# A change to a kernel

A Trainium2 kernel in raw Bass. Each change is traced through the code before it is run; then its result is given, and at the end why.

## The inputs

From the reference program:

~~~python
kernel_name = 'mk_seq_postln_d2_jaxref_r8_9c2f17'
~~~

The reference program's inputs, by name, type and shape:

~~~text
L0_attn_hidden_states: float32 [4, 512, 256]
L0_attn_Wq: float32 [2048, 256]
L0_attn_bq: float32 [2048]
L0_attn_Wk: float32 [512, 256]
L0_attn_bk: float32 [512]
L0_attn_Wv: float32 [512, 256]
L0_attn_bv: float32 [512]
L0_attn_Wo: float32 [256, 2048]
L0_ffn_select_weight: float32 [8, 256, 8]
L0_ffn_select_mean_diff: float32 [8, 256]
L0_ffn_imp_center: float32 [8]
L0_ffn_imp_slope: float32 [8]
L0_ffn_lora_update: float32 [8, 256, 8]
L0_ffn_lora_degen: float32 [8, 256, 8]
L0_ffn_bias_w: float32 [8, 256]
L0_ffn_debias_w: float32 [8, 256]
L1_attn_Wq: float32 [256, 256]
L1_attn_Wk: float32 [256, 256]
L1_attn_Wv: float32 [256, 256]
L1_attn_Wo: float32 [256, 256]
L1_attn_bo: float32 [256]
L1_ffn_G: float32 [256, 8]
L1_ffn_gate_w: float32 [8, 32, 256]
L1_ffn_up_w: float32 [8, 32, 256]
L1_ffn_down_w: float32 [8, 256, 32]
L1_ffn_lora_A: float32 [8, 16, 256]
L1_ffn_lora_B: float32 [8, 256, 16]
~~~

## The kernel

This version passes the check below. Parts that the changes do not touch are left out, as marked.

~~~python
from contextlib import ExitStack
import concourse.bass as bass
from concourse import mybir
F32 = mybir.dt.float32
F32R = mybir.dt.float32r
ALU = mybir.AluOpType
ACT = mybir.ActivationFunctionType
AX = mybir.AxisListType
P = 128
B, T, D = 4, 512, 256
KD = D // P
NT = T // P
# ... lines 13 to 27 left out
H1, DH1 = 16, 16
SCALE1 = DH1 ** -0.5
ROWS_S = 3 * DH1
HI_HI, LO_HI, HI_LO = slice(0, 2 * DH1, 2), slice(1, 2 * DH1, 2), slice(2 * DH1, 3 * DH1)
# ... lines 32 to 35 left out
SLOTS = 8
# ... lines 37 to 50 left out
def at_least(eng, sem, value):
    if not isinstance(value, int) or value > 0:
        eng.wait_ge(sem, value)
# ... lines 54 to 56 left out
    def __init__(self, eng, sem, each, b, n=0):
        self.eng, self.sem, self.base, self.n = eng, sem, each * b, n
# ... lines 59 to 77 left out
def layer0_attention(nc, a, kept, ctx):
    with ExitStack() as memory:
        def sb(name, shape, dt=F32):
            return memory.enter_context(nc.sbuf_tensor(name, [P] + shape, dt))
        def ps(name):
            return memory.enter_context(nc.psum_tensor(name, [P, 512], F32))
        def sem(name):
            return ctx.enter_context(nc.semaphore(name))
# ... lines 86 to 580 left out
                scale(b, 4)
                invert(b, 1)
                scaled_lo(b, 4)
                for n in range(5, H0):
                    scale(b, n)
                    if n % 2 == 1 and n > 5:
                        scaled_lo(b, n - 1)
                    if n == 5:
                        parts(b, 1)
                    if n in (6, 8, 10, 12):
                        map_lo(b, 4 + (n - 6) // 2)
                    if n in (9, 11) and more:
                        split_x(b + 1, (n - 9) // 2)
                    beside("project", n)
            dve.wait_ge(wk_in, 16)
            for k in range(KD):
                dve.tensor_copy(wkv_hi[:, k, 0:512], raw_k[:, k, :]).then_inc(wk_hi_ready, 1)
            for k in range(KD):
                split_x(0, k)
                split_keys(k)
            split_values()
            dve.wait_ge(kv_bias_in, 32)
            body(0, False, True)
            with dve.Fori(1, B - 1) as b:
                body(b, True, True)
            body(B - 1, True, False, beside)
            return residual, residual_stats, residual_merge
        first = First()
        first.sync, first.gpsimd, first.tensor, first.scalar, first.vector = sync, gpsimd, tensor, scalar, vector
        first.y_done, first.q_done, first.scaled, first.v_ready, first.sk_ready, first.zk_ready = y_done, q_done, scaled, v_ready, sk_ready, zk_ready
        first.kvT_done, first.sk_sum_step, first.xT_lo_ready, first.m_lo_ready = kvT_done, sk_sum_step, xT_lo_ready, m_lo_ready
        first.den_ready, first.res_ready, first.res_kept, first.stats_ready = den_ready, res_ready, res_kept, stats_ready
        return first
def by_tile(x):
    return x[:, :].rearrange("p (t o) -> p t o", o=1)
def over_last(x, n):
    return x.rearrange("p (a o) -> p a o", o=1).broadcast_to([x.shape[0], x.shape[1], n])
def over_tiles(x):
    return x.rearrange("p (o n) -> p o n", o=1).broadcast_to([P, NT, x.shape[1]])
def update_attention_experts(nc, a, kept, out, first):
    with ExitStack() as ctx:
        def sb(name, shape, dt=F32, parts=P):
            return ctx.enter_context(nc.sbuf_tensor(name, [parts] + shape, dt))
        def sem(name):
            return ctx.enter_context(nc.semaphore(name))
        xs, stats = kept.xs, kept.stats
        ident, ones, fw, md, slope, center, rank = kept.consts.values()
        fprod, fconst, down0, bo = kept.fprod, kept.fconst, kept.down0, kept.bo
        wqkv_hi, wqkv_lo = kept.wqkv_hi, kept.wqkv_lo
        wo = sb("wo1", [2, D])
        win_hi, win_lo = sb("win_hi", [KD, W1], F32R), sb("win_lo", [KD, W1], F32R)
        down1 = sb("down1", [3, D])
        half, ones_row, ones_row_ready = kept.half, kept.ones_row, sem("ones_row_ready")
        rstd1, xf, ssq, pr, gt, gmax, kmax, keep = kept.rstd1, kept.xf, kept.ssq, kept.pr, kept.gt, kept.gmax, kept.kmax, kept.keep
        hm, hmT, x1T, squared = kept.hm, kept.hmT, kept.x1T, kept.squared
        x2T_hi, x2T_lo, qk_hi, qk_lo = kept.x2T_hi, kept.x2T_lo, kept.qk_hi, kept.qk_lo
        qs, ks = kept.qs, kept.ks
        v = sb("v1", [2, NT, H1, 32])
        nmax = sb("nmax", [4, NT, 4])
        nmax_parts = sb("nmax_parts", [NT, 8], F32R)
        sh = sb("sh", [T], F32R, parts=8)
        probs = kept.shared
        raw = probs[:, :, :].rearrange("p s n -> p (s n)")
        ctT, rsum, cx = sb("ctT", [T]), sb("rsum", [NT, 4]), sb("cx", [NT, D])
        xk = sb("xk", [2, NT, D])
        x3T_hi, x3T_lo = sb("x3T_hi", [KD, T], F32R), sb("x3T_lo", [KD, T], F32R)
        th, sg, uw = sb("th", [2, E1 * F1]), sb("sg", [E1 * F1]), sb("uw", [E1 * F1])
        hid = sb("hid", [NT, 3 * P])
        turned = sb("turned", [3, T])
        hidT = turned
        lgT = turned[0:E1, KD, :]
        pr2 = x1T[:, 0, 0:NT * E0 * S0].rearrange("p (t n) -> p t n", t=NT)
        rt = {n: sb(f"rt_{n}", [NT, E1]) for n in (
            "rel", "e", "sc", "eq1", "key1", "pick1", "less", "eq2", "key2", "pick2", "both", "w", "wh")}
        rm = {n: sb(f"rm_{n}", [NT]) for n in ("max", "sum", "rsum", "max1", "kmax1", "max2", "kmax2")}
        ln = {i: {"bn": sb(f"ln{i}_bn", [NT, 6]), "tmp": sb(f"ln{i}_tmp", [NT, 3]), "mean_neg": sb(f"ln{i}_mean_neg", [NT]), "shift": sb(f"ln{i}_shift", [NT]), "var": sb(f"ln{i}_var", [NT]),
                  "rstd": sb(f"ln{i}_rstd", [NT])} for i in (3, 4)}
        ln[2] = kept.ln2
        side = [ctx.enter_context(nc.psum_tensor(f"side{i}", [P, 512], F32)) for i in range(2)]
        side_k = [x[:, :].rearrange("p (k n) -> p k n", k=KD) for x in side]
        side_t = side_k
        bank_s = [ctx.enter_context(nc.psum_tensor(f"bank_s{i}", [P, 512], F32)) for i in range(2)]
        bank_st = [ctx.enter_context(nc.psum_tensor(f"bank_st{i}", [P, 512], F32)) for i in range(2)]
        bank_c = ctx.enter_context(nc.psum_tensor("bank_c", [P, 512], F32))
        bank_t = ctx.enter_context(nc.psum_tensor("bank_t", [P, 512], F32))
        banks = {0: side[0], 1: side[1], "n": bank_st[1], "t": bank_t}
        def selection(b, i):
            return "n" if b == 0 else i
        def update_home(b):
            return 0 if b < 2 else "t"
        def by_k(home):
            return banks[home][:, :].rearrange("p (k n) -> p k n", k=KD)
        def score_bank(b, u):
            return (bank_s + bank_st)[u % 4] if b == 0 and u < 4 * LEAD else bank_s[u % 2]
        last_banks = ((side[1], side[0]), (bank_s[0], bank_s[1]), (bank_st[0], bank_st[1]), (bank_c, bank_t))
        tile_banks = tuple(bank[:, 0:D] for bank in bank_s + bank_st)
        def half_tiles(i):
            return slice(2 * i, 2 * i + 2)
        def half_tokens(i):
            return slice(2 * P * i, 2 * P * (i + 1))
        wo_in, raw_in = sem("wo1_in"), kept.raw_in
        w_hi_ready, w_lo_ready = sem("w1_hi_ready"), sem("w1_lo_ready")
        half_ready, zeros_ready, v_ones_ready, k_ones_in = sem("half_ready"), sem("zeros_ready"), sem("v_ones_ready"), [sem("k_ones_in0"), sem("k_ones_in1")]
        fprod_ready, fsum_done, fconst_ready = sem("fprod_ready"), sem("fsum_done"), sem("fconst_ready")
        rstd1_ready, x1_ready = sem("rstd1_ready"), sem("x1_ready")
        x1T_done, x1T_ready, ssq_ready = sem("x1T_done"), sem("x1T_ready"), sem("ssq_ready")
        pr_done, pr_ready, gate_step, zc_ready, ge_ready, gate_ready, hm_ready = (
            sem("pr_done"), sem("pr_ready"), sem("gate_step"), sem("zc_ready"), sem("ge_ready"), sem("gate_ready"), sem("hm_ready"))
        hmT_done, hmT_ready, up_done, r2_ready = sem("hmT_done"), sem("hmT_ready"), sem("up_done"), sem("r2_ready")
        bn_ready, merge_step, var_ready, rstd_ready, shift_ready, x_ready = (
            {i: sem(f"ln{i}_{n}_ready") for i in (2, 3, 4)} for n in ("bn", "merge", "var", "rstd", "shift", "x"))
        x2T_done, x2T_hi_ready, x2T_lo_ready, x2_kept = sem("x2T_done"), sem("x2T_hi_ready"), sem("x2T_lo_ready"), sem("x2_kept")
        qk_done, qk_hi_ready, qk_lo_ready = sem("qk_done"), sem("qk_hi_ready"), sem("qk_lo_ready")
        stack_in = [sem("stack_in0"), sem("stack_in1")]
        vp_done, v_ready = sem("vp_done"), sem("v1_ready")
        s_done, max_ready = sem("s_done"), sem("max_ready")
        nmax_hi_ready, nmax_lo_ready = sem("nmax_hi_ready"), sem("nmax_lo_ready")
        maxT_done, sh_ready, shift_in = sem("maxT_done"), sem("sh_ready"), sem("shift_in")
        st_done, p_ready, pv_done = sem("st_done"), sem("p_ready"), sem("pv_done")
        ct_ready, ctT_done, rsum_ready, cx_ready = sem("ct_ready"), sem("ctT_done"), sem("rsum_ready"), sem("cx_ready")
        wo_done, r3_ready = sem("wo_done"), sem("r3_ready")
        x3T_done, x3T_hi_ready, x3T_lo_ready = sem("x3T_done"), sem("x3T_hi_ready"), sem("x3T_lo_ready")
        up_in_done, gate_in_done = sem("up_in_done"), sem("gate_in_done")
        th_ready, uw_ready, sg_ready, hid_ready = sem("th_ready"), sem("uw_ready"), sem("sg_ready"), sem("hid_ready")
        lgT_done, lgT_ready, lg_done = sem("lgT_done"), sem("lgT_ready"), sem("lg_done")
        route_step, rel_ready, re_ready, w_ready = sem("route_step"), sem("rel_ready"), sem("re_ready"), sem("w_ready")
        hidT_done, hidT_ready, down_done, r4_ready = sem("hidT_done"), sem("hidT_ready"), sem("down_done"), sem("r4_ready")
        down1_in, stored = sem("down1_in"), [sem("stored0"), sem("stored1")]
        STACK_DMAS = 6
        def scores_beside(b, n, j):
            u = 4 * (n // 2 + LEAD) + j
            if u < 64:
                return [(b, u)]
            return [(b + 1, u - 64)] if b + 1 < B else []
        def expert_half(b):
            return 20 if b + 1 < B else 16
        block = ctx.enter_context(nc.Block())
        @block.sync
        def _(sp):
            first.sync(sp)
            def load_stack(b, i):
                half_, keys = divmod(i, 2)
                stack = ks if keys else qs
                base = ROW_TILE * half_
                hi_rows, lo_rows = ((HI_HI, LO_HI), HI_LO) if keys else ((HI_LO, HI_HI), LO_HI)
                def rows_out(src, rows_):
                    sp.dma_start(stack[base + rows_.start:base + rows_.stop:rows_.step, b % 2, :, :].bitcast(F32),
                                 src[:, i % 2, :].bitcast(F32)).then_inc(stack_in[half_], 16)
                at_least(sp, st_done, 64 * (b - 1))
                sp.wait_ge(qk_hi_ready, 4 * b + i + 1)
                for rows_ in hi_rows:
                    rows_out(qk_hi, rows_)
                sp.wait_ge(qk_lo_ready, 4 * b + i + 1)
                rows_out(qk_lo, lo_rows)
            def shift(b, g):
                sp.wait_ge(sh_ready, 4 * b + g + 1)
                heads = slice(4 * (g % 2), 4 * (g % 2) + 4)
                for i in range(2):
                    row = ROW_TILE * (g // 2) + ROWS_S + i
                    sp.dma_start(qs[row:row + 1, b % 2, heads, :].bitcast(F32), sh[4 * i:4 * i + 4, :].bitcast(F32)).then_inc(shift_in, 16)
# ... lines 741 to 758 left out
            def key_ones(parity):
                for half_ in range(2):
                    row = ROW_TILE * half_ + ROWS_S
                    sp.dma_start(ks[row:row + 2, parity, :, :].rearrange("p h (c m) -> p (h c) m", m=P).bitcast(F32),
                                 ones_row[:, :].rearrange("p (o m) -> p o m", o=1).broadcast_to([2, H1 // 2 * NT, P]).bitcast(F32)).then_inc(k_ones_in[parity], 16)
# ... lines 764 to 783 left out
        def _(pool):
            def rstd_x1(first_b, last_b):
                part = slice(NT * first_b, NT * last_b)
                pool.wait_ge(half_ready, 1)
                pool.wait_ge(first.stats_ready, last_b)
                pool.tensor_tensor(rstd1[:, part].rearrange("p (t o) -> p t o", o=1), stats[:, part, 1:2],
                                   half[:, part].rearrange("p (t o) -> p t o", o=1), ALU.pow).then_inc(rstd1_ready, last_b - first_b)
            def normalize_first():
                pool.wait_ge(rstd1_ready, 1)
                pool.wait_ge(first.res_kept, 1)
                for t in range(NT):
                    pool.tensor_scalar(xf[:, t, :], tile(xs, 0, t), tile(stats, 0, t)[:, 0:1], rstd1[:, t:t + 1], ALU.add, ALU.mult).then_inc(x1_ready, 1)
            def split_weights(i, n0, n1, hi, lo):
                pool.wait_ge(w_hi_ready, i + 1)
                pool.tensor_tensor(lo[:, :, :].rearrange("p k n -> p (k n)"), raw[:, n0:n1],
                                   hi[:, :, :].rearrange("p k n -> p (k n)").bitcast(F32), ALU.subtract).then_inc(w_lo_ready, 1)
            def rstd(i, b):
                pool.wait_ge(var_ready[i], b + 1)
                pool.tensor_tensor(ln[i]["rstd"][:, :], ln[i]["var"][:, :], half[:, 0:NT], ALU.pow).then_inc(rstd_ready[i], 1)
                pool.wait_ge(rstd_ready[i], b + 1)
                pool.tensor_tensor(ln[i]["shift"][:, :], ln[i]["mean_neg"][:, :], ln[i]["rstd"][:, :], ALU.mult).then_inc(shift_ready[i], 1)
            def hidden_update(b):
                pool.wait_ge(gate_ready, b + 1)
                for t in range(NT):
                    pool.tensor_tensor(hm[:, t, 0:E0 * R0].rearrange("p (n r) -> p n r", r=R0),
                                       pr[:, t, E0 * S0:E0 * (S0 + R0)].rearrange("p (n r) -> p n r", r=R0),
                                       over_last(hm[:, t, E0 * R0:U0], R0), ALU.mult).then_inc(hm_ready, 1)
            def keep_x2(b):
                pool.wait_ge(x2T_done, 2 * (b + 1))
                pool.wait_ge(kept.update_in, 32)
                pool.tensor_tensor(tiles(xs, b), xf[:, :, :], over_tiles(bo[:, :]), ALU.add).then_inc(x2_kept, 1)
            def body(b):
                if b + 1 < B:
                    rstd(2, b + 1)
                if b == 0:
                    rstd_x1(2, 3)
                if b > 0:
                    rstd(3, b - 1)
                if b + 1 < B:
                    keep_x2(b + 1)
                if b > 1:
                    rstd(4, b - 2)
                if b + 2 < B:
                    hidden_update(b + 2)
                if b == 0:
                    rstd_x1(3, 4)
                if b + 1 == B:
                    rstd(4, b - 1)
            def beside(stage, n):
                if stage == "setup":
                    pool.memset(half[:, :], -0.5).then_inc(half_ready, 1)
                if stage == "start":
                    rstd_x1(0, 2)
                    normalize_first()
                if stage == "keys summed":
                    hidden_update(0)
                    split_weights(0, 0, RAW_SPLIT, wqkv_hi, wqkv_lo)
                if stage == "scaled" and n == 7:
                    rstd(2, 0)
# ... lines 843 to 852 stand in the diff
            rstd(3, B - 1)
            rstd(4, B - 1)
        @block.tensor
        def _(pe):
            last_read = {}
            def take(bank):
                if bank in last_read:
                    pe.wait_ge(*last_read[bank])
            def turn(src, done, ready, b, i, home):
                pe.wait_ge(ready, NT * b + 2 * i + 2)
                take(home)
                for t in range(2):
                    for k in range(KD):
                        mm = pe.transpose(by_k(home)[:, k, t * P:(t + 1) * P], src[:, 2 * i + t, k * P:(k + 1) * P], ident[:, :])
                mm.then_inc(done, 1)
            def turn_x1(b, i):
                turn(xf, x1T_done, x1_ready, b, i, selection(b, i))
                last_read[selection(b, i)] = (x1T_ready, 2 * b + i + 1)
            def select(b, i):
                pe.wait_ge(x1T_ready, 2 * b + i + 1)
                take(selection(b, i))
                for t in range(2):
                    tok = (2 * i + t) * P
                    for k in range(KD):
                        mm = pe.matmul(by_k(selection(b, i))[:, t, 0:W0], x1T[:, k, tok:tok + P], fw[:, k, :], start=k == 0, stop=k == KD - 1)
                mm.then_inc(pr_done, 1)
                last_read[selection(b, i)] = (pr_ready, 2 * b + i + 1)
            def turn_hm(b):
                pe.wait_ge(hm_ready, NT * (b + 1))
                take(update_home(b))
                for t in range(NT):
                    mm = pe.transpose(banks[update_home(b)][0:U0, t * P:(t + 1) * P], hm[:, t, :], ident[:, :])
                mm.then_inc(hmT_done, 1)
                last_read[update_home(b)] = (hmT_ready, b + 1)
            def update(b, i):
                pe.wait_ge(hmT_ready, b + 1)
                take(i)
                for t in range(2):
                    tok = (2 * i + t) * P
                    mm = pe.matmul(side_t[i][:, t, :], hmT[:, tok:tok + P], down0[:, :], start=True, stop=True)
                mm.then_inc(up_done, 1)
                last_read[i] = (r2_ready, NT * b + 2 * i + 2)
            def turn_x2(b, i):
                turn(xf, x2T_done, x_ready[2], b, i, i)
                last_read[i] = (x2T_lo_ready, 2 * b + i + 1)
            def query_key(b, i):
                pe.wait_ge(w_lo_ready, 1)
                pe.wait_ge(x2T_lo_ready, 2 * (b + 1))
                take(i % 2)
                first = (i % 2) * D + (i // 2) * P
                cols = slice(first, first + P)
                n = 0
                for k in range(KD):
                    for lhs, rhs in split_passes(wqkv_hi[:, k, cols], wqkv_lo[:, k, cols], x2T_hi[:, k, :], x2T_lo[:, k, :]):
                        mm = pe.matmul(side[i % 2][:, :], lhs, rhs, start=n == 0, stop=n == 3 * KD - 1)
                        n += 1
                mm.then_inc(qk_done, 1)
                last_read[i % 2] = (qk_lo_ready, 4 * b + i + 1)
            def value(b, i):
                pe.wait_ge(x2T_lo_ready, 2 * (b + 1))
                take(i)
                for t in range(2):
                    tok = slice((2 * i + t) * P, (2 * i + t + 1) * P)
                    n = 0
                    for k in range(KD):
                        for lhs, rhs in split_passes(x2T_hi[:, k, tok], x2T_lo[:, k, tok], wqkv_hi[:, k, 2 * D:], wqkv_lo[:, k, 2 * D:]):
                            mm = pe.matmul(side_t[i][:, t, :], lhs, rhs, start=n == 0, stop=n == 3 * KD - 1)
                            n += 1
                mm.then_inc(vp_done, 1)
                last_read[i] = (v_ready, 2 * b + i + 1)
            def heads_of(h, rows_):
                first = ROW_TILE * (h // (H1 // 2))
                return slice(first, first + rows_), h % (H1 // 2)
            def score(b, h, t):
                if h % 8 == 0 and t == 0:
                    pe.wait_ge(stack_in[h // 8], 16 * STACK_DMAS * (b + 1))
                u = 4 * h + t
                at_least(pe, max_ready, 64 * b + u - (3 if b == 0 and u < 4 * LEAD else 1))
                part, slot = heads_of(h, ROWS_S)
                pe.matmul(score_bank(b, u)[:, :], qs[part, b % 2, slot, t * P:(t + 1) * P], ks[part, b % 2, slot, :],
                          start=True, stop=True).then_inc(s_done, 1)
            def turn_max(b, g):
                pe.wait_ge(nmax_lo_ready, 4 * b + g + 1)
                take("t")
                for t in range(NT):
                    mm = pe.transpose(bank_t[0:8, t * P:(t + 1) * P], nmax_parts[:, t, :].bitcast(F32), ident[:, :])
                mm.then_inc(maxT_done, 1)
                last_read["t"] = (sh_ready, 4 * b + g + 1)
            def turned_score(b, s, j):
                g, kt = divmod(s, 4)
                if b == 1 and s == 0 and j == 0:
                    pe.wait_ge(k_ones_in[1], 32)
                if kt == 0 and j == 0:
                    pe.wait_ge(shift_in, 32 * (4 * b + g + 1))
                if b == 0 and s == 0 and j < 2:
                    pe.wait_ge(max_ready, 4 * LEAD - 1 + j)
                h, u = 4 * g + j, 4 * s + j
                at_least(pe, p_ready, 64 * b + u - 1)
                part, slot = heads_of(h, ROWS_ST)
                pe.matmul(bank_st[u % 2][:, :], ks[part, b % 2, slot, kt * P:(kt + 1) * P], qs[part, b % 2, slot, :],
                          start=True, stop=True).then_inc(st_done, 1)
            def context(b, s):
                g, kt = divmod(s, 4)
                if s == 0:
                    pe.wait_ge(v_ready, 2 * (b + 1))
                    pe.wait_ge(v_ones_ready, 1)
                if kt == 0:
                    at_least(pe, ct_ready, 4 * b + g)
                pe.wait_ge(p_ready, 64 * b + 4 * s + 4)
                for j in range(4):
                    mm = pe.matmul(bank_c[32 * j:32 * j + 32, :], v[:, b % 2, kt, 4 * g + j, :], probs[:, (4 * s + j) % SLOTS, :],
                                   start=kt == 0, stop=kt == 3)
                mm.then_inc(pv_done, 1)
            def turn_context(b, g):
                pe.wait_ge(ct_ready, 4 * b + g + 1)
                take("t")
                for t in range(NT):
                    mm = pe.transpose(bank_t[:, t * P:(t + 1) * P], ctT[:, t * P:(t + 1) * P], ident[:, :])
                mm.then_inc(ctT_done, 1)
                last_read["t"] = (cx_ready, 4 * b + g + 1)
            def out_project(b, c):
                pe.wait_ge(cx_ready, 4 * (b + 1))
                pe.wait_ge(wo_in, 16)
                take(c)
                for half_ in range(2):
                    for i in range(2):
                        mm = pe.matmul(side_t[c][:, half_, :], cx[:, 2 * half_ + i, c * P:(c + 1) * P], wo[:, i, :], start=i == 0, stop=i == 1)
                mm.then_inc(wo_done, 1)
                last_read[c] = (r3_ready, 2 * b + c + 1)
            def out_project_last(b):
                pe.wait_ge(cx_ready, 4 * (b + 1))
                for t in range(NT):
                    c, half_ = divmod(t, 2)
                    for i in range(2):
                        mm = pe.matmul(tile_banks[t], cx[:, 2 * half_ + i, c * P:(c + 1) * P], wo[:, i, :], start=i == 0, stop=i == 1)
                    mm.then_inc(wo_done, 1)
            def turn_x3(b, i):
                turn(xk[:, b % 2], x3T_done, x_ready[3], b, i, i)
                last_read[i] = (x3T_lo_ready, 2 * b + i + 1)
            def route(b):
                pe.wait_ge(x3T_lo_ready, 2 * (b + 1))
                take("t")
                n = 0
                for k in range(KD):
                    for lhs, rhs in split_passes(win_hi[:, k, WA + WB:], win_lo[:, k, WA + WB:], x3T_hi[:, k, :], x3T_lo[:, k, :]):
                        mm = pe.matmul(bank_t[0:E1, :], lhs, rhs, start=n == 0, stop=n == 3 * KD - 1)
                        n += 1
                mm.then_inc(lgT_done, 1)
            def turn_logits(b):
                pe.wait_ge(lgT_ready, b + 1)
                for t in range(NT):
                    mm = pe.matmul(bank_t[:, t * E1:(t + 1) * E1], lgT[:, t * P:(t + 1) * P], ident[0:E1, 0:E1], start=True, stop=True)
                mm.then_inc(lg_done, 1)
                last_read["t"] = (rel_ready, b + 1)
            def expert_part(b, t, cols, bank, done):
                tok = slice(t * P, (t + 1) * P)
                n = 0
                for k in range(KD):
                    for lhs, rhs in split_passes(x3T_hi[:, k, tok], x3T_lo[:, k, tok], win_hi[:, k, cols], win_lo[:, k, cols]):
                        mm = pe.matmul(bank[:, 0:cols.stop - cols.start], lhs, rhs, start=n == 0, stop=n == 3 * KD - 1)
                        n += 1
                mm.then_inc(done, 1)
            def expert_up(b, t):
                take(0)
                expert_part(b, t, slice(WA, WA + WB), side[0], up_in_done)
                last_read[0] = (uw_ready, NT * b + t + 1)
            def expert_gate(b, t):
                take(1)
# ... lines 1021 to 1050 left out
            def body(b):
                more, most, back, back2 = b + 1 < B, b + 2 < B, b > 0, b > 1
                e = expert_half(b)
                for n in range(2 * SUBS):
# ... lines 1055 to 1071 left out
                    if n in (12, 13) and more:
                        value(b + 1, n - 12)
# ... lines 1074 to 1109 left out
                mm.then_inc(fsum_done, 1)
                last_read["n"] = (fconst_ready, 1)
            maps = 8 * (B - 1)
            def beside(stage, n):
                if stage == "key":
                    if n == 0:
                        constant_sums()
                    if n in (1, 2):
                        turn_x1(0, n - 1)
                    if n == 3:
                        select(0, 0)
                if stage == "query":
                    if n == 0:
                        select(0, 1)
                    if n == 6:
                        take("n")
                    if n == 7:
                        last_read[0] = (first.m_lo_ready, maps + 1)
                        turn_hm(0)
                    if n == 8:
                        take(0)
                    if n == 10:
                        last_read[0] = (first.m_lo_ready, maps + 3)
                        pe.wait_ge(kept.update_in, 32)
                        update(0, 0)
                    if n == 13:
                        last_read[1] = (first.m_lo_ready, maps + 4)
                        update(0, 1)
                if stage == "project":
                    if n == 3:
                        take(0)
                    if n == 5:
                        take(1)
                    if n == 10:
                        last_read[0] = (first.m_lo_ready, maps + 7)
                        turn_x2(0, 0)
                    if n == 12:
                        last_read[1] = (first.m_lo_ready, maps + 8)
                        turn_x2(0, 1)
                    if n == 14:
                        query_key(0, 0)
            first.tensor(pe, beside)
            query_key(0, 1)
            for i in range(2):
                turn_x1(1, i)
            for i in range(2):
                select(1, i)
            value(0, 0)
            pe.wait_ge(first.scaled, H0 * B)
            pe.wait_ge(first.den_ready, 2 * B)
            last_read["t"] = (first.res_ready, B)
            for h in range(LEAD):
                for t in range(NT):
                    score(0, h, t)
                if h == 0:
# ... lines 1165 to 1175 stand in the diff
            for b in range(B):
                body(b)
            context(B - 1, SUBS - 1)
            turn_context(B - 1, 3)
            pe.wait_ge(ct_ready, 4 * B)
            out_project_last(B - 1)
            for i in range(2):
                turn_x3(B - 1, i)
            route(B - 1)
            turn_logits(B - 1)
            expert_gate(B - 1, 0)
            expert_up(B - 1, 0)
            for t in range(1, NT):
                if t == NT - 1:
                    pe.wait_ge(rel_ready, B)
                expert_part(B - 1, t, slice(WA, WA + WB), last_banks[t][1], up_in_done)
                expert_part(B - 1, t, slice(0, WA), last_banks[t][0], gate_in_done)
            for c in range(3):
                turn_hidden(B - 1, c)
            expert_out_last(B - 1)
        @block.scalar
        def _(act):
            def normalize(i, b, x, ts=range(NT)):
                act.wait_ge(shift_ready[i], b + 1)
                for t in ts:
                    act.activation(x[:, t, :], x[:, t, :], ACT.Identity, bias=ln[i]["shift"][:, t:t + 1],
                                   scale=ln[i]["rstd"][:, t:t + 1]).then_inc(x_ready[i], 1)
            def x1T_out(b, i):
                act.wait_ge(x1T_done, 2 * b + i + 1)
                act.activation(x1T[:, :, half_tokens(i)], by_k(selection(b, i)), ACT.Copy).then_inc(x1T_ready, 1)
            def squares(b, ts):
                act.wait_ge(x1_ready, NT * (b + 1))
                at_least(act, hm_ready, NT * b)
                at_least(act, up_done, 2 * b)
                for t in ts:
                    act.activation(squared[:, t, :], xf[:, t, :], ACT.Square, accum_out=ssq[:, t:t + 1]).then_inc(ssq_ready, 1)
            def gate_exp(b):
                act.wait_ge(zc_ready, b + 1)
                act.activation(gt["e"][:, :, :], gt["zc"][:, :, :], ACT.Exp, scale=-1.0).then_inc(ge_ready, 1)
            def hmT_out(b):
                act.wait_ge(hmT_done, b + 1)
                act.activation(hmT[:, :], banks[update_home(b)][0:U0, :], ACT.Copy).then_inc(hmT_ready, 1)
            def x2T_out(b, i):
                act.wait_ge(x2T_done, 2 * b + i + 1)
                if b == 0:
                    act.wait_ge(first.kvT_done, B)
                    act.wait_ge(first.sk_sum_step, (NT - 1) * B)
                act.activation(x2T_hi[:, :, half_tokens(i)], side_k[i], ACT.Copy).then_inc(x2T_hi_ready, 1)
            def qk_out(b, i):
                act.wait_ge(qk_done, 4 * b + i + 1)
                at_least(act, stack_in[1 - i // 2], 16 * STACK_DMAS * (b + i // 2))
                act.activation(qk_hi[:, i % 2, :], side[i % 2][:, :], ACT.Copy).then_inc(qk_hi_ready, 1)
            def value_out(b, i):
                act.wait_ge(v_ones_ready, 1)
                at_least(act, pv_done, SUBS * (b - 1))
                act.wait_ge(vp_done, 2 * b + i + 1)
                act.activation(v[:, b % 2, half_tiles(i), :, 0:DH1], side[i][:, :].rearrange("p (t h d) -> p t h d", t=2, d=DH1),
                               ACT.Copy).then_inc(v_ready, 1)
            def exponentials(b, s, js):
                if 0 in js:
                    at_least(act, pv_done, SUBS * b + s - 1)
                for j in js:
                    u = 4 * s + j
                    act.wait_ge(st_done, 64 * b + u + 1)
                    act.activation(probs[:, u % SLOTS, :], bank_st[u % 2][:, :], ACT.Exp, scale=SCALE1).then_inc(p_ready, 1)
# ... lines 1241 to 1244 left out
            def context_out(b, g):
                act.wait_ge(pv_done, SUBS * b + 4 * g + 4)
                at_least(act, ctT_done, 4 * b + g)
                act.activation(ctT[:, :], bank_c[:, :], ACT.Copy).then_inc(ct_ready, 1)
# ... lines 1249 to 1264 left out
            def body(b):
                more, most, back, back2 = b + 1 < B, b + 2 < B, b > 0, b > 1
                e = expert_half(b)
                for n in range(2 * SUBS):
# ... lines 1269 to 1287 left out
                    if n in (12, 13) and more:
                        value_out(b + 1, n - 12)
                    if n == 13 and back:
                        lgT_out(b - 1)
                    if n in (14, 15) and more:
                        qk_out(b + 1, n - 12)
                    if n in (16, 17) and most:
                        x1T_out(b + 2, n - 16)
                    if n == (16 if more else 15) and back:
                        route_exp(b - 1)
                    if n in (17, 18) and most:
                        squares(b + 2, (0, 1) if n == 17 else (2, 3))
                    if n in (20, 21) and back2:
                        normalize(4, b - 2, xk[:, b % 2], (0, 1) if n == 20 else (2, 3))
                    if n in (e + 1, e + 3, e + 5, e + 7) and back:
                        tanh(b - 1, (n - e) // 2)
                    if n == 24 and most:
                        gate_exp(b + 2)
                    if n == 27 and more:
                        shift_out(b + 1, 0)
                    if n == 30 and most:
                        hmT_out(b + 2)
                    if n in (e + 9, e + 10, e + 11) and back:
                        hidden_out(b - 1, n - e - 9)
            def split_weights(i, n0, n1, hi):
                act.wait_ge(raw_in[i], 16)
                act.activation(hi[:, :, :].rearrange("p k n -> p (k n)"), raw[:, n0:n1], ACT.Copy).then_inc(w_hi_ready, 1)
            def beside(stage, n):
                if stage == "key":
                    if n == 0:
                        act.wait_ge(kept.consts_in, 16 * len(kept.consts))
                        act.wait_ge(first.xT_lo_ready, KD * B)
                        act.activation(ones_row[:, :], ones[0:2, :], ACT.Copy).then_inc(ones_row_ready, 1)
                    if n in (1, 2):
                        x1T_out(0, n - 1)
                    if n == 2:
                        squares(0, range(NT))
                if stage == "state":
                    act.wait_ge(first.sk_ready, NT * B)
                    act.wait_ge(first.v_ready, NT * B)
                    split_weights(0, 0, RAW_SPLIT, wqkv_hi)
                if stage == "query":
                    if n == 3:
                        gate_exp(0)
                    if n == 7:
                        hmT_out(0)
                if stage == "project":
                    if n in (9, 10):
                        normalize(2, 0, xf, (0, 1) if n == 9 else (2, 3))
                    if n in (12, 14):
                        x2T_out(0, (n - 12) // 2)
            first.scalar(act, beside)
            for i in range(2):
                qk_out(0, i)
            for i in range(2):
                x1T_out(1, i)
            squares(1, range(NT))
            value_out(0, 0)
# ... lines 1346 to 1355 stand in the diff
                body(b)
            context_out(B - 1, 3)
            normalize(4, B - 2, xk[:, (B - 2) % 2])
            normalize(3, B - 1, xk[:, (B - 1) % 2])
            for i in range(2):
                x3T_out(B - 1, i)
            lgT_out(B - 1)
            route_exp(B - 1)
            for t in range(NT):
                tanh(B - 1, t, last_banks[t][0])
            for c in range(3):
                hidden_out(B - 1, c)
            normalize(4, B - 1, xk[:, (B - 1) % 2])
        @block.vector
        def _(dve):
            def normalize_x1(b, ts=range(NT)):
                dve.wait_ge(rstd1_ready, b + 1)
                at_least(dve, x2_kept, b)
                for t in ts:
                    dve.tensor_scalar(xf[:, t, :], tile(xs, b, t), tile(stats, b, t)[:, 0:1],
                                      rstd1[:, NT * b + t:NT * b + t + 1], ALU.add, ALU.mult).then_inc(x1_ready, 1)
            def first_max(step, values, eq, top):
                step(dve.tensor_reduce(top[:, :], values, AX.X, ALU.max))
                step(dve.tensor_tensor(eq[:, :, :], values, over_last(top[:, :], E0), ALU.is_equal))
            def first_pick(step, key, eq, mask, ktop):
                step(dve.tensor_tensor(key[:, :, :], eq[:, :, :], over_tiles(rank[:, :]), ALU.mult))
                step(dve.tensor_reduce(ktop[:, :], key[:, :, :], AX.X, ALU.max))
                step(dve.tensor_tensor(mask[:, :, :], key[:, :, :], over_last(ktop[:, :], E0), ALU.is_equal))
            GATE_STEPS = 14
            def projections(b, i):
                dve.wait_ge(pr_done, 2 * b + i + 1)
                dve.tensor_tensor(pr[:, half_tiles(i), :], by_k(selection(b, i))[:, :, 0:W0],
                                  fconst[:, :].rearrange("p (o n) -> p o n", o=1).broadcast_to([P, 2, W0]), ALU.subtract).then_inc(pr_ready, 1)
            def gate_distances(b):
                step = Steps(dve, gate_step, GATE_STEPS, b)
                dve.wait_ge(pr_ready, 2 * (b + 1))
                step(dve.tensor_tensor(pr2[:, :, :], pr[:, :, 0:E0 * S0], pr[:, :, 0:E0 * S0], ALU.mult))
                dve.tensor_reduce(gt["score"][:, :, :], pr2[:, :, :].rearrange("p t (n s) -> p t n s", s=S0), AX.X, ALU.add)
                dve.wait_ge(ssq_ready, NT * (b + 1))
                step(dve.scalar_tensor_tensor(out=gt["dist"][:, :, :], in0=pr[:, :, W0 - E0:W0], scalar=-2.0,
                                              in1=over_last(ssq[:, :], E0), op0=ALU.mult, op1=ALU.add))
            def gate_inverse(b):
                step = Steps(dve, gate_step, GATE_STEPS, b, 2)
                step(dve.reciprocal(gt["rdist"][:, :, :], gt["dist"][:, :, :]))
            def gate_scores(b):
                step = Steps(dve, gate_step, GATE_STEPS, b, 3)
                step(dve.tensor_tensor(gt["rel"][:, :, :], gt["score"][:, :, :], gt["rdist"][:, :, :], ALU.mult))
                step(dve.tensor_tensor(gt["cent"][:, :, :], gt["rel"][:, :, :], over_tiles(center[:, :]), ALU.subtract))
                step(dve.tensor_tensor(gt["z"][:, :, :], gt["cent"][:, :, :], over_tiles(slope[:, :]), ALU.mult))
                dve.tensor_scalar(gt["zc"][:, :, :], gt["z"][:, :, :], Z_MIN, None, ALU.max).then_inc(zc_ready, 1)
            def gate_largest(b):
                step = Steps(dve, gate_step, GATE_STEPS, b, 6)
                dve.wait_ge(ge_ready, b + 1)
                step(dve.tensor_scalar(gt["e1"][:, :, :], gt["e"][:, :, :], 1.0, None, ALU.add))
                step(dve.reciprocal(gt["gate"][:, :, :], gt["e1"][:, :, :]))
# ... lines 1411 to 1451 left out
            def split_maxima(b, g):
# ... lines 1453 to 1456 left out
                dve.tensor_tensor(nmax_parts[:, :, 4:8], nmax[:, g, :, :], nmax_parts[:, :, 0:4].bitcast(F32), ALU.subtract).then_inc(nmax_lo_ready, 1)
            def context_out(b, g):
# ... lines 1459 to 1462 left out
                dve.reciprocal(rsum[:, :, :].rearrange("p t (j o) -> p t j o", o=1), tj[:, :, :, DH1:DH1 + 1]).then_inc(rsum_ready, 1)
                dve.wait_ge(rsum_ready, 4 * b + g + 1)
                for t in range(NT):
                    cp = dve.tensor_tensor(cx[:, t, 4 * g * DH1:4 * (g + 1) * DH1].rearrange("p (j d) -> p j d", d=DH1),
                                           tj[:, t, :, 0:DH1], over_last(rsum[:, t, :], DH1), ALU.mult)
# ... lines 1468 to 1708 left out
class Kept:
    CONSTS = (("ident", [P]), ("ones_pp", [P]), ("fw", [KD, W0]), ("md", [KD, 2 * E0]), ("slope", [E0]), ("center", [E0]), ("rank", [E0]))
    def __init__(self, nc, ctx):
        def sb(name, shape, dt=F32, parts=P, home=ctx):
            return home.enter_context(nc.sbuf_tensor(name, [parts] + shape, dt))
# ... lines 1714 to 1734 left out
        self.qs, self.ks = sb("qs", [2, H1 // 2, T], F32R), sb("ks", [2, H1 // 2, T], F32R)
# ... lines 1736 to 1767 left out
def laid_out(i):
# ... lines 1769 to 1771 left out
    def by_place(w):
        return w.reshape(D, 2, H1 // 2, DH1).swapaxes(2, 3).reshape(D, D)
# ... lines 1774 to 1815 left out
~~~

## The check

Each version is built for the chip and then run in the instruction-level simulator with its race detector on. The run must end, and the outputs must be finite and agree with the reference within bounds. A version can fail by a data race, a semaphore race, a deadlock, NaN or inf, wrong values, a read of memory that it has not written, or a refusal by the build. The simulator fills memory that was never written with NaN and refuses most reads of bytes that still belong to an earlier tile. The race detector takes semaphore waits and drains, with what follows from them, as order. Queue order serves between TensorE's matmuls and transposes, except in the row-tile case below; on another engine it does not order a compute instruction's write after an earlier compute instruction's read, whatever the distance. It also counts as data races, when nothing orders them, two engines on one PSUM bank and 32-partition quadrant, reads included; two matmuls from different row tiles of one tiling mode into one bank and quadrant; and two Pool instructions in which different Q7 cores both read or both write the same 16 partitions, the cores being counted from each operand's start partition. A wait on an engine's compute instruction covers its earlier compute instructions. Most reads of SBUF or PSUM bytes last written under another tensor's name are refused, padding included.

## Change 1, to the kernel above

~~~diff
--- before.py
+++ after.py
@@ -843,10 +843,14 @@
             first.gpsimd(pool, beside)
             keep_x2(0)
             pool.wait_ge(first.y_done, H0 * B)
-            pool.memset(v[:, :, :, :, :], 0.0).then_inc(zeros_ready, 1)
-            pool.wait_ge(zeros_ready, 1)
+            pool.wait_ge(x1_ready, 2 * NT)
+            for parity in range(2):
+                for t in range(NT):
+                    pool.memset(v[:, parity, t, :, DH1 + 1:], 0.0).then_inc(zeros_ready, 1)
+            pool.wait_ge(zeros_ready, 2 * NT)
             pool.memset(v[:, :, :, :, DH1:DH1 + 1], 1.0).then_inc(v_ones_ready, 1)
             hidden_update(1)
+            pool.wait_ge(nmax_lo_ready, 1)
             split_weights(1, RAW_SPLIT, RAW_END, win_hi, win_lo)
             for b in range(B):
                 body(b)
@@ -1165,11 +1169,11 @@
                     query_key(0, 2)
                 if h == 1:
                     query_key(0, 3)
-                if h == 2:
-                    value(0, 1)
                 if h == 4:
                     turn_max(0, 0)
                 if h == 5:
+                    value(0, 1)
+                if h == 6:
                     turn_hm(1)
             pe.wait_ge(k_ones_in[0], 32)
             pe.wait_ge(first.res_ready, B)
@@ -1346,10 +1350,10 @@
             gate_exp(1)
             for i in (2, 3):
                 qk_out(0, i)
-            value_out(0, 1)
             act.wait_ge(first.y_done, H0 * B)
             split_weights(1, RAW_SPLIT, RAW_END, win_hi)
             shift_out(0, 0)
+            value_out(0, 1)
             hmT_out(1)
             act.wait_ge(w_lo_ready, 2)
             for b in range(B):
~~~

### Trace

1. Hunks in order.
- Pool: the full `v` memset becomes 8 memsets of columns `DH1 + 1:`, `zeros_ready` rises to 8, and a wait `x1_ready >= 2 * NT` is added in front. `nmax_lo_ready >= 1` is waited before `split_weights(1, ...)`.
- PE: `value(0, 1)` moves from h==2 to h==5, and `turn_hm(1)` from h==5 to h==6. This touches `side[1]`, `side[0]`, `vp_done` and `hmT_done`.
- ACT: `value_out(0, 1)` moves behind `split_weights` hi and `shift_out(0, 0)`.

2. Coverage of `v`, shape [128, 2, 4, 16, 32], DH1=16. Each memset takes [128, 16, 15], columns 17..31. The trips run from (0,0) to (0,3) and from (1,0) to (1,3), 8 in all. The ones memset takes column 16. Columns 0..15 were zeroed before; who writes them now? `value_out(b, i)` writes `v[:, b % 2, half_tiles(i), :, 0:DH1]`, tiles 0,1 then 2,3. `context(0, 0)` waits `v_ready >= 2`, and parity 1 waits 4. All 32 columns are therefore written under the name `v1` before the matmul reads them.

3. Counts: 8 increments of 1 meet `zeros_ready >= 2 * NT` = 8. The ones memset follows, and `v_ones_ready` reaches 1. That wait covers all the zeros, so ACT and PE, which wait on `v_ones_ready`, see them. Every Pool memset starts at partition 0, so each Q7 core keeps its own 16 partitions. The operands are fp32 in SBUF, legal on Pool.

4. `v` can reuse layer 0's bytes. Every memset still follows `y_done >= H0 * B`. The ACT write of columns 0..15 follows `act.wait_ge(v_ones_ready, 1)`, which comes after that same Pool wait. It therefore inherits the order the full memset had.

5. Can `x1_ready >= 8` block? `normalize_first` gives 4 on Pool. `normalize_x1(1)` on DVE gives 4 more after `rstd1_ready >= 2` and `x2_kept >= 1`. `rstd_x1(0, 2)` and `keep_x2(0)` both precede the new wait. PE needs the same 8 in `turn_x1(1, i)` before `value(0, 0)`. ACT reaches its first `v_ones_ready` wait only after `squares(1)`, which also needs 8. Nothing printed upstream of the eighth increment needs `v_ones_ready`. The DVE call site is left out. The DVE increments follow Pool's through `x2_kept`, so the value cannot be met by a different mix.

6. Can `nmax_lo_ready >= 1` on Pool close a cycle? `split_maxima(0, 0)` needs the maxima of h 0..3, scores u=0..15. Those need the stacks from `qk_hi` and `qk_lo`, whose weights were split under `w_lo_ready` 1. Only `w_lo_ready` 2 is now later. ACT waits for it after `shift_out(0, 0)`, `value_out(0, 1)` and `hmT_out(1)`. `hidden_update(1)` stands before the new Pool wait, so `turn_hm(1)` gets `hm_ready` 8. No cycle is printed. The `raw` bytes shared with `probs` remain protected by `act.wait_ge(w_lo_ready, 2)` before the exponentials.

7. PE against ACT order. PE runs `turn_max(0, 0)` at h=4, `value(0, 1)` at h=5 and `turn_hm(1)` at h=6. ACT runs `shift_out(0, 0)`, `value_out(0, 1)`, `hmT_out(1)`. The orders agree. `turn_max` uses `bank_t` and needs no `v_ready`, so the moved ACT copy cannot hold it up.

8. Banks. `value(0, 1)` does `take(1)`, whose record is `(qk_lo_ready, 4)` from `query_key(0, 3)` at h==1. Both ACT's and DVE's reads of `side[1]` must be over; does qk_lo cover the ACT read? The lo split needs the hi result, but its wait is in left-out lines; the old position used the same record. `value` then records `(v_ready, 2)`. `turn_hm(1)` takes `side[0]` under `(qk_lo_ready, 3)` from `query_key(0, 2)`, as before. Scores use `bank_s` and `bank_st`, apart from both.

9. Is h==6 ever reached? The loop is `for h in range(LEAD)`, and LEAD is left out. With LEAD = 6, `turn_hm(1)` would vanish and `hmT_out(1)` would wait for ever on `hmT_done >= 2`. The old h==5 shows only LEAD >= 6. The body gives a hint. `scores_beside` puts the next batch's h at `n // 2 + LEAD - 16`, and ACT runs `shift_out(b + 1, 0)` at n == 27. Under LEAD = 6, h=3 is scored only at n 26 and 27, leaving no slack for maximum, split and turn. Under LEAD = 7 it is scored at n 24 and 25. That favours 7 or more, without proof.

10. Last use of batch 0's x2T: the later `value(0, 1)` still precedes `body(0)` on PE, and so any `turn_x2(1, i)`. `x2T_out` for b=1 waits on `x2T_done` 3, which comes after it. The operands are therefore not overwritten early.

11. Weighing: no race or gap is found in the printed lines. The largest exposure is a hang if LEAD were 6, and the n == 27 schedule speaks against that. The riskiest new access is PE's read of columns 0..15 of `v`, no longer zeroed, closed by `pe.wait_ge(v_ready, 2 * (b + 1))`. The forecast is a pass.

Verdict before the run: it passes the check (chance of passing: 83 in 100).

### Result

The version passed the check. It also gave the right result on a Trainium2 chip.

## Why change 1 passed

A near version read memory that it had not written, or went out of bounds:

~~~text
RuntimeError: Attempt to read data for psum tensor bank_c (id: 14) accessed memory that's potentially conflicting with
  - bank_y (line 113, 
~~~

From that version to this one:

~~~diff
--- before.py
+++ after.py
@@ -636,5 +636,5 @@
         x2T_hi, x2T_lo, qk_hi, qk_lo = kept.x2T_hi, kept.x2T_lo, kept.qk_hi, kept.qk_lo
         qs, ks = kept.qs, kept.ks
-        v = sb("v1", [2, NT, H1, DH1 + 1])
+        v = sb("v1", [2, NT, H1, 32])
         nmax = sb("nmax", [4, NT, 4])
         nmax_parts = sb("nmax_parts", [NT, 8], F32R)
@@ -681,5 +681,5 @@
         wo_in, raw_in = sem("wo1_in"), kept.raw_in
         w_hi_ready, w_lo_ready = sem("w1_hi_ready"), sem("w1_lo_ready")
-        half_ready, v_ones_ready, k_ones_in = sem("half_ready"), sem("v_ones_ready"), [sem("k_ones_in0"), sem("k_ones_in1")]
+        half_ready, zeros_ready, v_ones_ready, k_ones_in = sem("half_ready"), sem("zeros_ready"), sem("v_ones_ready"), [sem("k_ones_in0"), sem("k_ones_in1")]
         fprod_ready, fsum_done, fconst_ready = sem("fprod_ready"), sem("fsum_done"), sem("fconst_ready")
         rstd1_ready, x1_ready = sem("rstd1_ready"), sem("x1_ready")
@@ -844,4 +844,9 @@
             keep_x2(0)
             pool.wait_ge(first.y_done, H0 * B)
+            pool.wait_ge(x1_ready, 2 * NT)
+            for parity in range(2):
+                for t in range(NT):
+                    pool.memset(v[:, parity, t, :, DH1 + 1:], 0.0).then_inc(zeros_ready, 1)
+            pool.wait_ge(zeros_ready, 2 * NT)
             pool.memset(v[:, :, :, :, DH1:DH1 + 1], 1.0).then_inc(v_ones_ready, 1)
             hidden_update(1)
@@ -960,5 +965,5 @@
                 pe.wait_ge(p_ready, 64 * b + 4 * s + 4)
                 for j in range(4):
-                    mm = pe.matmul(bank_c[32 * j:32 * j + DH1 + 1, :], v[:, b % 2, kt, 4 * g + j, :], probs[:, (4 * s + j) % SLOTS, :],
+                    mm = pe.matmul(bank_c[32 * j:32 * j + 32, :], v[:, b % 2, kt, 4 * g + j, :], probs[:, (4 * s + j) % SLOTS, :],
                                    start=kt == 0, stop=kt == 3)
                 mm.then_inc(pv_done, 1)
~~~

The deciding place is `act.activation(ctT[:, :], bank_c[:, :], ACT.Copy)`, which copies all 128 partitions of `bank_c`. In the near version `v` ended in `DH1 + 1` = 17 columns, and each matmul wrote only `bank_c[32 * j:32 * j + DH1 + 1, :]`. Rows 17 to 31 of each 32-row group had not been written under the name `bank_c` when that copy first runs. The message reports a read of `bank_c` conflicting with `bank_y`. It names no instruction, so that copy is the likely reader. The rule is the check's: most reads of bytes last written under another tensor's name are refused.

The passing version writes `bank_c[32 * j:32 * j + 32, :]` from 32 columns of `v`, so the four groups cover all 128 rows. That needs columns 17 to 31 of `v` to hold data. Eight memsets over `v[:, parity, t, :, DH1 + 1:]` supply them, the ones memset fills column 16, and `value_out` fills 0 to 15. `pool.wait_ge(zeros_ready, 2 * NT)` requires all 8 increments before `v_ones_ready` rises. `context` waits on `v_ones_ready` and on `v_ready` at `2 * (b + 1)`, so dropping the zeros under columns 0 to 15 leaves no gap.

The trace in hindsight. The forecast was right. Step 2 decided it: columns 0 to 15, 16 and 17 to 31 each have a writer before `context`; step 3 adds the order. The trace never named the full-height `bank_c` copy, the reason columns 17 to 31 matter.

Step 9 was a guess on the left-out value of LEAD. The pass settles it: with LEAD at 6, `turn_hm(1)` would never be issued and `hmT_out(1)` would wait for ever on `hmT_done` at 2, so LEAD is at least 7. Step 5 left the DVE call site open and step 8 the wait in the low-part split; the simulator run found no deadlock or race there. For the chip, only the one correct result is shown.

To carry over. When a full-tile memset is narrowed, list a writer for every column the matmul still reads, and check that the matmul's output rows cover every PSUM row a later full-height copy reads.
